# A change to a kernel

A Trainium2 kernel in Tile for eight cores. Each change is traced through the code before it is run; then its result is given, and at the end why.

## The inputs

From the reference program:

~~~python
kernel_name = 'mk_xattn_ffn_d1_seqx_r4_c6fb13'
~~~

The reference program's inputs, by name, type and shape, before any split over the cores:

~~~text
x: bfloat16 [4, 512, 256]
ctx_1024: bfloat16 [4, 1024, 256]
L0_xattn_Wq: bfloat16 [256, 256]
L0_xattn_bq: bfloat16 [256]
L0_xattn_Wo: bfloat16 [256, 256]
L0_xattn_bo: bfloat16 [256]
L0_ffn_wg1: bfloat16 [256, 64]
L0_ffn_bg1: bfloat16 [64]
L0_ffn_wg2: bfloat16 [64, 40]
L0_ffn_bg2: bfloat16 [40]
L0_ffn_We: bfloat16 [20, 256, 256]
L0_ffn_be: bfloat16 [20, 256]
~~~

## The kernel

This version passes the check below.

~~~python
from contextlib import ExitStack
import concourse.bass as bass
import concourse.tile as tile
from concourse import mybir
BF = mybir.dt.bfloat16
F32 = mybir.dt.float32
AF = mybir.ActivationFunctionType
OP = mybir.AluOpType
ET = mybir.EngineType
E = 20
def input_shard_spec():
    return {
        "x": (("core_a", "core_b"), None, None),
        "ctx_1024": (("core_a", "core_b"), None, None),
        "L0_xattn_Wq": ("hbm", None),
        "L0_xattn_bq": ("hbm",),
    }
def kernel(tc, ins, outs):
    nc = tc.nc
    ins = {k: v[tuple(slice(None) for _ in v.shape)] for k, v in ins.items()}
    x, ctx = ins["x"], ins["ctx_1024"]
    out = outs[0]
    with ExitStack() as es:
        cp = es.enter_context(tc.sbuf_pool(name="const", bufs=1))
        wp = es.enter_context(tc.sbuf_pool(name="work", bufs=2))
        pp = es.enter_context(tc.sbuf_pool(name="pexp", bufs=4))
        ps_o = es.enter_context(tc.psum_pool(name="ps_o", bufs=1))
        ps_t = es.enter_context(tc.psum_pool(name="ps_t", bufs=1))
        ps_e = es.enter_context(tc.psum_pool(name="ps_e", bufs=2))
        ps_s_stack = es.enter_context(ExitStack())
        ps_s = ps_s_stack.enter_context(tc.psum_pool(name="ps_s", bufs=2))
        es.enter_context(tc.manual_schedule(engines={ET.PE, ET.Activation, ET.DVE, ET.Pool, ET.SP}))
        V, A, P, T = nc.vector, nc.scalar, nc.gpsimd, nc.tensor
        x_sb = cp.tile([128, 4, 256], BF, name="x_sb")
        wq_sb = cp.tile([128, 256], BF, name="wq_sb")
        ctx_sb = cp.tile([128, 8, 256], BF, name="ctx_sb")
        cr = ctx[0].rearrange("(p n) d -> p n d", n=8)
        wo_sb = cp.tile([128, 2, 256], BF, name="wo_sb")
        xo_sb = cp.tile([128, 2, 256], BF, name="xo_sb")
        we_sb = cp.tile([128, E, 2, 256], BF, name="we_sb")
        wer = ins["L0_ffn_We"].rearrange("e (p k) o -> p e k o", k=2)
        bq_c = cp.tile([128, 1], BF, name="bq_c")
        bo_b = cp.tile([128, 256], BF, name="bo_b")
        wg1_sb = cp.tile([128, 2, 128], BF, name="wg1_sb")
        bg1_c = cp.tile([128, 1], BF, name="bg1_c")
        wg2_sb = cp.tile([128, E], BF, name="wg2_sb")
        bg2_b = cp.tile([128, E], BF, name="bg2_b")
        be_sb = cp.tile([128, 256], BF, name="be_sb")
        ident = cp.tile([128, 128], BF, name="ident")
        msk = cp.tile([128, 8], F32, name="msk")
        vt = cp.tile([128, 8, 8, 18], BF, name="vt")
        eps = cp.tile([128, 1], F32, name="eps")
        c128 = cp.tile([128, 128], BF, name="c128")
        gbp = [cp.tile([128, 128], BF, name=f"gbp{c}") for c in range(2)]
        A.preload_act_table_set("natural_log_exp_and_others")
        xr = x[0].rearrange("(p n) d -> p n d", n=4)
        nc.sync.dma_start(out=x_sb[:, 0:2], in_=xr[:, 0:2])
        nc.scalar.dma_start(out=x_sb[:, 2:4], in_=xr[:, 2:4])
        nc.scalar.dma_start(out=wq_sb[:], in_=ins["L0_xattn_Wq"])
        nc.sync.dma_start(out=ctx_sb[:, 0:4], in_=cr[:, 0:4])
        nc.scalar.dma_start(out=ctx_sb[:, 4:8], in_=cr[:, 4:8])
        nc.sync.dma_start(out=bq_c[:], in_=ins["L0_xattn_bq"].unsqueeze(1))
        nc.sync.dma_start(out=wo_sb[:], in_=ins["L0_xattn_Wo"].rearrange("(n p) d -> p n d", p=128))
        warm = cp.tile([128, 512], BF, name="warm")
        V.memset(warm[:], 0.0)
        V.memset(eps[:], 1e-5)
        V.memset(c128[:], 1.0 / 128)
        P.memset(ident[:], 1.0)
        P.affine_select(out=ident[:], in_=ident[:], pattern=[[1, 128]], base=0, channel_multiplier=-1,
                        compare_op=OP.is_equal, fill=0.0)
        P.memset(msk[:], 1.0)
        P.affine_select(out=msk[:], in_=msk[:], pattern=[[-16, 8]], base=0,
                        channel_multiplier=1, compare_op=OP.is_ge, fill=0.0)
        P.affine_select(out=msk[:], in_=msk[:], pattern=[[16, 8]], base=15,
                        channel_multiplier=-1, compare_op=OP.is_ge, fill=0.0)
        P.memset(vt[:, :, :, 16:18], 1.0)
        hmask = cp.tile([128, 128], BF, name="hmask")
        P.tensor_copy(out=hmask[:].rearrange("p (h e) -> p h e", e=16), in_=msk[:].unsqueeze(2).broadcast_to([128, 8, 16]))
        mhalf = cp.tile([128, 1], F32, name="mhalf")
        P.memset(mhalf[:], -0.5)
        P.memset(wg1_sb[:], 0.0)
        P.memset(wg2_sb[:], 0.0)
        P.memset(be_sb[:], 0.0)
        P.memset(bg1_c[:], 0.0)
        for c in range(2):
            P.memset(gbp[c][:], 0.0)
        nc.sync.dma_start(out=bo_b[:], in_=ins["L0_xattn_bo"].unsqueeze(0).broadcast_to([128, 256]))
        pid = nc.sync.partition_id()
        nc.sync.dma_start(out=xo_sb[:],
                          in_=x[0].rearrange("(u c p) d -> p u c d", u=2, p=128)[:, bass.ds(pid % 2, 1)])
        nc.sync.dma_start(out=wg1_sb[:, :, 0:64], in_=ins["L0_ffn_wg1"].rearrange("(p k) h -> p k h", k=2))
        nc.sync.dma_start(out=bg1_c[0:64], in_=ins["L0_ffn_bg1"].unsqueeze(1))
        nc.sync.dma_start(out=wg2_sb[0:64], in_=ins["L0_ffn_wg2"][:, 0:E])
        nc.sync.dma_start(out=bg2_b[:], in_=ins["L0_ffn_bg2"][0:E].unsqueeze(0).broadcast_to([128, E]))
        nc.sync.dma_start(out=be_sb[0:E], in_=ins["L0_ffn_be"][:, :])
        for i in range(4):
            nc.sync.dma_start(out=we_sb[:, 5 * i:5 * i + 5], in_=wer[:, 5 * i:5 * i + 5])
        pwarm = [ps_s.tile([128, 512], F32, name="s") for _ in range(2)]
        for i in range(6):
            T.matmul(pwarm[i % 2][:], warm[:, 0:128], warm[:], start=True, stop=True)
        wqT = cp.tile([128, 2, 128], BF, name="wqT")
        ctxT = cp.tile([128, 2, 1024], BF, name="ctxT")
        kT = cp.tile([128, 1024], BF, name="kT")
        bq_f = cp.tile([128, 1], F32, name="bq_f")
        bqm = cp.tile([128, 1], F32, name="bqm")
        xn = cp.tile([128, 4, 256], BF, name="xn")
        xnT = [cp.tile([128, 2, 256], BF, name=f"xnT{a}") for a in range(2)]
        qT = cp.tile([128, 512], BF, name="qT")
        qp = cp.tile([128, 8, 512], BF, name="qp")
        st = wp.tile([128, 4, 6], F32, name="st")
        mv = wp.tile([128, 4, 2], F32, name="mv")
        lnv = wp.tile([128, 4], F32, name="lnv")
        r1 = wp.tile([128, 4], F32, name="r1")
        pcs = {}
        def ctx_tp(hf):
            pc = ps_e.tile([128, 2, 512], BF, name="pe")
            for n in range(4 * hf, 4 * hf + 4):
                for k in range(2):
                    T.transpose(pc[:, k, (n % 4) * 128:(n % 4 + 1) * 128], ctx_sb[:, n, k * 128:(k + 1) * 128],
                                ident[:])
            pcs[hf] = pc
        def ctx_ev(hf):
            A.copy(out=ctxT[:, :, hf * 512:(hf + 1) * 512], in_=pcs[hf][:])
        def k_half(hf):
            pk = ps_o.tile([128, 512], F32, name="po")
            for k in range(2):
                T.matmul(pk[:], wqT[:, k], ctxT[:, k, hf * 512:(hf + 1) * 512], start=k == 0, stop=k == 1)
            A.activation(out=kT[:, hf * 512:(hf + 1) * 512], in_=pk[:], func=AF.Identity, bias=bq_f[:])
        def v_half(hf):
            pv = ps_t.tile([128, 4, 128], BF, name="pt")
            for n in range(4):
                T.transpose(pv[:, n], kT[:, (4 * hf + n) * 128:(4 * hf + n + 1) * 128], ident[:])
            V.tensor_copy(out=vt[:, 4 * hf:4 * hf + 4, :, 0:16], in_=pv[:].rearrange("p n (h e) -> p n h e", e=16))
        pt = ps_t.tile([128, 2, 128], BF, name="pt")
        for k in range(2):
            T.transpose(pt[:, k], wq_sb[:, k * 128:(k + 1) * 128], ident[:])
        A.copy(out=wqT[:], in_=pt[:])
        px = [ps_s.tile([128, 2, 256], BF, name="s") for _ in range(2)]
        for n in range(4):
            V.bn_stats(out=st[:, n], in_=x_sb[:, n])
        for n in range(4):
            V.bn_aggr(out=mv[:, n], in_=st[:, n])
        ctx_tp(0)
        A.activation(out=lnv[:], in_=mv[:, :, 1], func=AF.Ln, bias=eps[:])
        A.activation(out=r1[:], in_=lnv[:], func=AF.Exp, scale=-0.5)
        ctx_ev(0)
        V.tensor_copy(out=bq_f[:], in_=bq_c[:])
        V.tensor_tensor(out=bqm[:], in0=bq_f[:], in1=msk[:, 0:1], op=OP.mult)
        ctx_tp(1)
        ctx_ev(1)
        for n in range(4):
            V.tensor_scalar(out=xn[:, n], in0=x_sb[:, n], scalar1=mv[:, n, 0:1], scalar2=r1[:, n:n + 1],
                            op0=OP.subtract, op1=OP.mult)
            if n == 3:
                k_half(0)
            for k in range(2):
                T.transpose(px[n // 2][:, k, (n % 2) * 128:(n % 2 + 1) * 128], xn[:, n, k * 128:(k + 1) * 128],
                            ident[:])
            if n == 2:
                V.tensor_copy(out=xnT[0][:], in_=px[0][:])
        V.tensor_copy(out=xnT[1][:], in_=px[1][:])
        pq = [ps_s.tile([128, 256], F32, name="s") for _ in range(2)]
        for a in range(2):
            for k in range(2):
                T.matmul(pq[a][:], wqT[:, k], xnT[a][:, k], start=k == 0, stop=k == 1)
        V.tensor_scalar(out=qp[:, 0, 0:256], in0=pq[0][:], scalar1=bq_f[:], scalar2=msk[:, 0:1], op0=OP.add,
                        op1=OP.mult)
        A.activation(out=qp[:, 0, 256:512], in_=pq[1][:], func=AF.Identity, scale=msk[:, 0:1], bias=bqm[:])
        k_half(1)
        for a in range(2):
            V.tensor_scalar(out=qT[:, 256 * a:256 * a + 256], in0=pq[a][:], scalar1=bq_f[:], scalar2=None, op0=OP.add)
        stiles, ptiles, potiles = {}, {}, {}
        def S(u):
            h, kp = divmod(u, 4)
            s = ps_s.tile([128, 2, 512], F32, name="s")
            for g in range(2):
                kc = 2 * kp + g
                T.matmul(s[:, g], kT[:, kc * 128:(kc + 1) * 128], qp[:, h], start=True, stop=True)
            stiles[u] = s
        def EXP(u):
            p = pp.tile([128, 2, 512], BF, name="p")
            A.activation(out=p[:], in_=stiles.pop(u)[:], func=AF.Exp, scale=0.25)
            ptiles[u] = p
        def AV(u):
            h, kp = divmod(u, 4)
            if kp == 0:
                potiles[h] = ps_o.tile([128, 4, 17], F32, name="po")
            po, p = potiles[h], ptiles.pop(u)
            for g in range(2):
                for n in range(4):
                    T.matmul(po[:, n], p[:, g, n * 128:(n + 1) * 128], vt[:, 2 * kp + g, h, 0:17],
                             start=(kp == 0 and g == 0 and n == 0), stop=(kp == 3 and g == 1 and n == 3),
                             skip_group_check=True)
        att2 = cp.tile([128, 2, 9, 4, 16], BF, name="att")
        att = att2[:, 0]
        P.memset(att2[:, :, 8], 0.0)
        P.memset(att2[:, 1, 0:8], 0.0)
        sel = {}
        attT = [cp.tile([128, 2, 128], BF, name=f"attT{c}") for c in range(2)]
        def norm(h):
            po = potiles.pop(h)
            rz = wp.tile([128, 4], F32, name="rz")
            V.reciprocal(out=rz[:], in_=po[:, :, 16])
            V.tensor_tensor(out=att[:, h], in0=po[:, :, 0:16],
                            in1=rz[:].unsqueeze(2).broadcast_to([128, 4, 16]), op=OP.mult)
        def att_t(h, nh):
            pt = ps_t.tile([128, 128], BF, name="pt")
            src = att2[:].rearrange("p s h n d -> p (s h n d)")[:, bass.ds(sel["pe"] * 576 + 64 * h, 128)]
            T.transpose(pt[:], src, ident[:])
            for hh in range(nh):
                for jj in range(2):
                    src = pt[64 * hh:64 * hh + 64].rearrange("p (r a b) -> p b a r", a=2, b=2)[:, jj]
                    hl = (h + hh) % 4
                    V.tensor_copy(out=attT[h // 4][64 * jj:64 * jj + 64, :, 32 * hl:32 * hl + 32], in_=src)
        woT = cp.tile([128, 2, 256], BF, name="woT")
        bg1_f = cp.tile([128, 1], F32, name="bg1_f")
        y_bf = [cp.tile([128, 256], BF, name=f"y{c}") for c in range(2)]
        R = [dict(), dict()]
        def wo_t():
            pt = ps_t.tile([128, 2, 256], BF, name="pt")
            for a in range(2):
                for n in range(2):
                    T.transpose(pt[:, a, n * 128:(n + 1) * 128], wo_sb[:, n, 128 * a:128 * a + 128], ident[:])
            V.tensor_copy(out=woT[:], in_=pt[:])
        def late_consts():
            V.tensor_copy(out=bg1_f[:], in_=bg1_c[:])
        def pw_pre(c, pool, name):
            pw = pool.tile([128, 256], F32, name=name)
            T.matmul(pw[:], ident[:], xo_sb[:, c], start=True, stop=False, skip_group_check=True)
            T.matmul(pw[:], c128[:], bo_b[:], start=False, stop=False, skip_group_check=True)
            R[c]["pw"] = pw
        def wo(c):
            for a in range(2):
                T.matmul(R[c]["pw"][:], attT[c][:, a], woT[:, a], start=False, stop=a == 1, skip_group_check=True)
        def ln_stats(c):
            pw = R[c]["pw"]
            st2 = wp.tile([128, 6], F32, name="st2")
            mv2 = wp.tile([128, 2], F32, name="mv2")
            V.bn_stats(out=st2[:], in_=pw[:])
            V.bn_aggr(out=mv2[:], in_=st2[:])
            r2 = wp.tile([128, 1], F32, name="r2")
            if c == 0:
                ve = wp.tile([128, 1], F32, name="ve")
                V.tensor_scalar(out=ve[:], in0=mv2[:, 1:2], scalar1=1e-5, scalar2=None, op0=OP.add)
                P.tensor_tensor(out=r2[:], in0=ve[:], in1=mhalf[:], op=OP.pow)
            else:
                lv2 = wp.tile([128, 1], F32, name="lv2")
                A.activation(out=lv2[:], in_=mv2[:, 1:2], func=AF.Ln, bias=eps[:])
                A.activation(out=r2[:], in_=lv2[:], func=AF.Exp, scale=-0.5)
            R[c].update(mv=mv2, r2=r2)
        def ln_apply(c):
            xf = wp.tile([128, 256], BF, name="xf")
            V.tensor_scalar(out=xf[:], in0=R[c]["pw"][:], scalar1=R[c]["mv"][:, 0:1], scalar2=R[c]["r2"][:],
                            op0=OP.subtract, op1=OP.mult)
            R[c]["xf"] = xf
        def x1_copy(c):
            x1 = cp.tile([128, 256], F32, name=f"x1{c}")
            if c == 0:
                V.tensor_copy(out=x1[:], in_=R[c]["pw"][:])
            else:
                A.copy(out=x1[:], in_=R[c]["pw"][:])
            R[c]["x1"] = x1
        def xf_t(c):
            pt = ps_t.tile([128, 2, 128], BF, name="pt")
            xfr = R[c]["xf"][:].rearrange("p (a k) -> p k a", k=2)
            for k in range(2):
                T.transpose(pt[:, k], xfr[:, k], ident[:])
            xfT = cp.tile([128, 2, 128], BF, name=f"xfT{c}")
            V.tensor_copy(out=xfT[:], in_=pt[:])
            R[c]["xfT"] = xfT
        def h_mm(c):
            ph = ps_t.tile([128, 128], F32, name="pt")
            for k in range(2):
                T.matmul(ph[:], wg1_sb[:, k], R[c]["xfT"][:, k], start=k == 0, stop=k == 1)
            R[c]["ph"] = ph
        def gelu(c):
            gT = wp.tile([128, 128], BF, name="gT")
            A.activation(out=gT[:], in_=R[c]["ph"][:], func=AF.Gelu, bias=bg1_f[:])
            R[c]["gT"] = gT
        def logits(c):
            pl = ps_t.tile([128, E], F32, name="pt")
            T.matmul(pl[:], c128[:], bg2_b[:], start=True, stop=False)
            T.matmul(pl[:], R[c]["gT"][:], wg2_sb[:], start=False, stop=True)
            m8 = wp.tile([128, 8], F32, name="m8")
            V.max(out=m8[:], in_=pl[:])
            nm_ = wp.tile([128, 1], F32, name="nm")
            V.tensor_scalar(out=nm_[:], in0=m8[:, 0:1], scalar1=(-1.0 if c == 0 else -0.5), scalar2=None, op0=OP.mult)
            mk = wp.tile([128, E], F32, name="mk")
            V.tensor_scalar(out=mk[:], in0=pl[:], scalar1=m8[:, 1:2], scalar2=None, op0=OP.is_ge)
            R[c].update(pl=pl, m8=m8, nm=nm_, mk=mk)
        def sm_exp(c):
            ex = wp.tile([128, E], F32, name="ex")
            es_ = wp.tile([128, 1], F32, name="es")
            A.activation(out=ex[:], in_=R[c]["pl"][:], func=AF.Exp, bias=R[c]["nm"][:], accum_out=es_[:])
            R[c].update(ex=ex, es=es_)
        def sm_tanh(c):
            tn = wp.tile([128, E], F32, name="tn")
            A.activation(out=tn[:], in_=R[c]["pl"][:], func=AF.Tanh, scale=0.5, bias=R[c]["nm"][:])
            om = wp.tile([128, E], F32, name="om")
            V.tensor_scalar(out=om[:], in0=tn[:], scalar1=-1.0, scalar2=1.0, op0=OP.mult, op1=OP.add)
            V.reciprocal(out=om[:], in_=om[:])
            ex = wp.tile([128, E], F32, name="ex")
            es_ = wp.tile([128, 1], F32, name="es")
            V.scalar_tensor_tensor(out=ex[:], in0=tn[:], scalar=1.0, in1=om[:], op0=OP.add, op1=OP.mult,
                                   accum_out=es_[:])
            R[c].update(ex=ex, es=es_)
        def gates(c):
            r = R[c]
            rs = wp.tile([128, 1], F32, name="rs")
            V.reciprocal(out=rs[:], in_=r["es"][:])
            gt = wp.tile([128, E], F32, name="gt")
            V.scalar_tensor_tensor(out=gt[:], in0=r["ex"][:], scalar=rs[:], in1=r["mk"][:], op0=OP.mult, op1=OP.mult)
            r.update(gt=gt)
        def gb_copy(c):
            V.tensor_copy(out=gbp[c][:, 0:E], in_=R[c]["gt"][:])
        def gb_t(c):
            pt = ps_t.tile([128, 128], BF, name="pt")
            T.transpose(pt[:], gbp[c][:], ident[:])
            gbT = wp.tile([128, 128], BF, name="gbT")
            V.tensor_copy(out=gbT[:], in_=pt[:])
            R[c]["gbT"] = gbT
        U = [cp.tile([128, E, 256], BF, name=f"U{c}") for c in range(2)]
        acc = [cp.tile([128, 256], F32, name=f"acc{i}") for i in range(3)]
        py = {}
        def ex_mm(c, e2, pool, nm):
            pe = pool.tile([128, 512], F32, name=nm)
            for k in range(2):
                T.matmul(pe[:], R[c]["xfT"][:, k], we_sb[:, 2 * e2:2 * e2 + 2, k], start=k == 0, stop=k == 1)
            return pe
        def ev_plain(c, e2, pe, eng):
            dst = U[c][:, 2 * e2:2 * e2 + 2].rearrange("p e o -> p (e o)")
            if eng is A:
                A.copy(out=dst, in_=pe[:])
            else:
                V.tensor_copy(out=dst, in_=pe[:])
        def ev_gated(c, e2, pe):
            for j in range(2):
                e = 2 * e2 + j
                A.activation(out=U[c][:, e], in_=pe[:, 256 * j:256 * j + 256], func=AF.Copy,
                             scale=R[c]["gt"][:, e:e + 1])
        def stt(c, e, src, dst, add):
            V.scalar_tensor_tensor(out=dst, in0=src, scalar=R[c]["gt"][:, e:e + 1], in1=add, op0=OP.mult, op1=OP.add)
        def add_in(c, es_, lhs):
            for e in es_:
                T.matmul(py[c][:], lhs(e), U[c][:, e], start=False, stop=False, skip_group_check=True)
        def be_in(c):
            t = ps_o.tile([128, 256], F32, name="po")
            T.matmul(t[:], R[c]["gbT"][:], be_sb[:], start=True, stop=False, skip_group_check=True)
            py[c] = t
        first = [True, True]
        def sttA(src, e):
            i = e % 2
            if i == 1 and first[1]:
                V.tensor_scalar(out=acc[1][:], in0=src, scalar1=R[0]["gt"][:, e:e + 1], scalar2=None, op0=OP.mult)
            else:
                stt(0, e, src, acc[i][:], R[0]["x1"][:] if i == 0 and first[0] else acc[i][:])
            first[i] = False
        def exA_evac(e2):
            ev_plain(0, e2, ex_mm(0, e2, ps_e, "pe"), V)
        def exA_U(e2):
            for j in range(2):
                sttA(U[0][:, 2 * e2 + j], 2 * e2 + j)
        def exA_gated(e2):
            pe = ex_mm(0, e2, ps_e, "pe")
            for j in range(2):
                sttA(pe[:, 256 * j:256 * j + 256], 2 * e2 + j)
        def qp_mask(h):
            V.tensor_scalar(out=qp[:, h], in0=qT[:], scalar1=msk[:, h:h + 1], scalar2=None, op0=OP.mult)
        sq = cp.tile([128, 3, 512], BF, name="sq")
        nrm = cp.tile([128, 3], F32, name="nrm")
        flag = cp.tile([128, 1], mybir.dt.int32, name="flag")
        def g_sq(i):
            src = qT[:] if i == 0 else kT[:, 512 * i - 512:512 * i]
            P.tensor_tensor(out=sq[:, i], in0=src, in1=src, op=OP.mult)
            P.tensor_scalar(out=sq[:, i], in0=sq[:, i], scalar1=1e30, scalar2=None, op0=OP.min)
        def g_mm(i):
            ps = ps_e.tile([128, 512], F32, name="pe")
            T.matmul(ps[:], hmask[:], sq[:, i], start=True, stop=True)
            V.reduce_max(out=nrm[:, i:i + 1], in_=ps[:], axis=mybir.AxisListType.X)
        def g_flag():
            k2 = wp.tile([128, 1], F32, name="k2")
            V.tensor_tensor(out=k2[:], in0=nrm[:, 1:2], in1=nrm[:, 2:3], op=OP.max)
            b1 = wp.tile([128, 1], F32, name="b1")
            V.tensor_tensor(out=b1[:], in0=nrm[:, 0:1], in1=k2[:], op=OP.mult)
            V.tensor_scalar(out=b1[:], in0=b1[:], scalar1=65536.0, scalar2=None, op0=OP.is_gt)
            bad = wp.tile([128, 1], BF, name="bad")
            V.scalar_tensor_tensor(out=bad[:], in0=k2[:], scalar=1e8, in1=b1[:], op0=OP.is_gt, op1=OP.max)
            ps = ps_e.tile([128, 1], F32, name="pe")
            T.matmul(ps[:], c128[:], bad[:], start=True, stop=True)
            V.tensor_scalar(out=flag[:], in0=ps[:], scalar1=0.0, scalar2=None, op0=OP.is_gt)
        def guard():
            fl = nc.values_load(flag[0:1, 0:1], min_val=0, max_val=1,
                                skip_runtime_bounds_check_because="the flag is a comparison result, 0 or 1")
            sel["pe"] = fl
            with tc.If(fl != 0, preferred_fallthrough_block=False):
                with tc.For_i(0, 32, 1) as i:
                    mx = wp.tile([128, 2], F32, name="mx")
                    sc = [ps_e.tile([128, 512], F32, name="pe") for _ in range(2)]
                    for a in range(2):
                        T.matmul(sc[a][:], qp[:].rearrange("p h q -> p (h q)")[:, bass.ds(i * 128, 128)],
                                 kT[:, 512 * a:512 * a + 512], start=True, stop=True)
                        V.reduce_max(out=mx[:, a:a + 1], in_=sc[a][:], axis=mybir.AxisListType.X)
                    nmx = wp.tile([128, 1], F32, name="nmx")
                    V.tensor_tensor(out=nmx[:], in0=mx[:, 0:1], in1=mx[:, 1:2], op=OP.max)
                    V.tensor_scalar(out=nmx[:], in0=nmx[:], scalar1=-0.25, scalar2=None, op0=OP.mult)
                    ep = wp.tile([128, 8, 128], BF, name="ep")
                    for a in range(2):
                        A.activation(out=ep[:, 4 * a:4 * a + 4].rearrange("p c k -> p (c k)"), in_=sc[a][:],
                                     func=AF.Exp, scale=0.25, bias=nmx[:])
                    pt = ps_t.tile([128, 8, 128], BF, name="pt")
                    for kc in range(8):
                        T.transpose(pt[:, kc], ep[:, kc], ident[:])
                    eT = wp.tile([128, 8, 128], BF, name="eT")
                    V.tensor_copy(out=eT[:], in_=pt[:])
                    vh = wp.tile([128, 8, 17], BF, name="vh")
                    V.tensor_copy(out=vh[:], in_=vt[:].rearrange("p c h e -> p c (h e)")[:, :, bass.ds((i // 4) * 18, 17)])
                    o = ps_e.tile([128, 17], F32, name="pe")
                    for kc in range(8):
                        T.matmul(o[:], eT[:, kc], vh[:, kc], start=kc == 0, stop=kc == 7)
                    rz = wp.tile([128, 1], F32, name="rzs")
                    V.reciprocal(out=rz[:], in_=o[:, 16:17])
                    V.tensor_scalar(out=att2[:].rearrange("p s h n d -> p (s h n d)")[:, bass.ds(i * 16 + 576, 16)],
                                    in0=o[:, 0:16], scalar1=rz[:], scalar2=None, op0=OP.mult)
        fill = {u: [] for u in range(32)}
        pre = {u: [] for u in range(32)}
        def at(u, f, *a):
            fill[u].append(lambda: f(*a))
        for h in range(2, 8):
            at(h - 2, qp_mask, h)
        at(1, g_sq, 0)
        at(1, g_sq, 1)
        at(1, g_sq, 2)
        at(3, wo_t)
        at(4, g_mm, 0)
        at(5, g_mm, 1)
        at(6, g_mm, 2)
        at(7, g_flag)
        at(5, late_consts)
        at(13, guard)
        at(14, att_t, 0, 2)
        at(16, att_t, 2, 2)
        at(17, pw_pre, 0, ps_t, "pt")
        at(18, wo, 0)
        at(18, ln_stats, 0)
        at(18, ln_apply, 0)
        at(18, x1_copy, 0)
        at(20, xf_t, 0)
        pre[21].append(lambda: h_mm(0))
        at(21, lambda: A.preload_act_table_set("gelu_and_others"))
        at(21, gelu, 0)
        at(21, lambda: A.preload_act_table_set("natural_log_exp_and_others"))
        at(21, exA_evac, 0)
        at(21, exA_evac, 1)
        at(21, logits, 0)
        at(21, exA_evac, 2)
        at(21, exA_evac, 3)
        at(22, sm_exp, 0)
        at(22, gates, 0)
        at(22, gb_copy, 0)
        at(23, gb_t, 0)
        at(23, exA_gated, 4)
        at(24, exA_U, 0)
        at(24, att_t, 4, 2)
        at(25, exA_gated, 5)
        at(26, exA_U, 1)
        at(27, exA_gated, 6)
        at(28, att_t, 6, 1)
        at(28, exA_U, 2)
        at(29, exA_gated, 7)
        S(0)
        v_half(0)
        S(1)
        v_half(1)
        qp_mask(1)
        for u in range(32):
            EXP(u)
            for f in pre[u]:
                f()
            if u + 2 < 32:
                S(u + 2)
            AV(u)
            if u % 4 == 3:
                norm(u // 4)
            for f in fill[u]:
                f()
        ps_s_stack.close()
        ps_w = es.enter_context(tc.psum_pool(name="ps_w", bufs=1, reuse_waits="tile"))
        ps_x = es.enter_context(tc.psum_pool(name="ps_x", bufs=3, reuse_waits="tile"))
        p8 = ex_mm(0, 8, ps_e, "pe")
        ev_gated(0, 8, p8)
        p9 = ex_mm(0, 9, ps_e, "pe")
        ev_gated(0, 9, p9)
        pw_pre(1, ps_w, "pw")
        att_t(7, 1)
        sttA(U[0][:, 6], 6)
        wo(1)
        ln_stats(1)
        A.preload_act_table_set("gelu_and_others")
        sttA(U[0][:, 7], 7)
        ln_apply(1)
        x1_copy(1)
        be_in(0)
        add_in(0, range(16, 20), lambda e: ident[:])
        xf_t(1)
        h_mm(1)
        gelu(1)
        B = {}
        def mmB(e2, pool=None):
            B[e2] = ex_mm(1, e2, pool or ps_x, "pe" if pool else "px")
        V.tensor_tensor(out=acc[2][:], in0=acc[0][:], in1=acc[1][:], op=OP.add)
        mmB(0)
        ev_plain(1, 0, B[0], A)
        logits(1)
        mmB(1)
        sm_tanh(1)
        ev_plain(1, 1, B[1], A)
        V.tensor_tensor(out=y_bf[0][:], in0=acc[2][:], in1=py[0][:], op=OP.add)
        mmB(2)
        ev_plain(1, 2, B[2], A)
        mmB(3, ps_e)
        ev_plain(1, 3, B[3], A)
        mmB(4, ps_e)
        gates(1)
        gb_copy(1)
        ev_gated(1, 4, B[4])
        mmB(5)
        ev_gated(1, 5, B[5])
        mmB(6)
        D = cp.tile([128, 8, 128], BF, name="D")
        for e in range(8):
            V.tensor_scalar(out=D[:, e], in0=ident[:], scalar1=R[1]["gt"][:, e:e + 1], scalar2=None, op0=OP.mult)
        accB = cp.tile([128, 256], F32, name="accB")
        def sttB(e2):
            for j in range(2):
                e = 2 * e2 + j
                stt(1, e, B[e2][:, 256 * j:256 * j + 256], accB[:], R[1]["x1"][:] if e == 12 else accB[:])
        mmB(7)
        ev_gated(1, 7, B[7])
        gb_t(1)
        sttB(6)
        mmB(8)
        sttB(8)
        mmB(9, ps_e)
        ev_gated(1, 9, B[9])
        be_in(1)
        add_in(1, range(0, 8), lambda e: D[:, e])
        add_in(1, (8, 9, 10, 11, 14, 15, 18, 19), lambda e: ident[:])
        V.tensor_tensor(out=y_bf[1][:], in0=accB[:], in1=py[1][:], op=OP.add)
        ev = cp.tile([128, 2, 8, 256], BF, name="ev")
        ov = out[:, :, :].rearrange("b s d -> (b s) d").rearrange("(r n p) d -> p n r d", r=8, p=128)
        with tc.collective(replica_groups=[list(range(8))], shared_outs=[ev[:]], sems=2) as cc:
            for c in range(2):
                cc.remote_dma_broadcast_einops(ev[:, c], y_bf[c][:], remote_sem=cc.sems[c], repeat="R p f -> S p R f")
            for c in range(2):
                cc.wait_inc(cc.sems[c], 16, acquire=[ev[:, c]])
                nc.sync.dma_start(out=ov[:, c], in_=ev[:, c])
~~~

## The check

Each version is built for the chip and then run in the instruction-level simulator with its race detector on. The run must end, and the outputs must be finite and agree with the reference within bounds. A version can fail by a data race, a semaphore race, a deadlock, NaN or inf, wrong values, a read of memory that it has not written, or a refusal by the build. The simulator fills memory that was never written with NaN and refuses most reads of bytes that still belong to an earlier tile. Tile gives a tile its slot at its first write; tiles of one tag take their slots in the order in which the code first writes them, while other ready work may be reordered; a deadlock over slots is found when the kernel is built.

## Change 1, to the kernel above

~~~diff
--- before.py
+++ after.py
@@ -1,3 +1,4 @@
+import math
 from contextlib import ExitStack
 import concourse.bass as bass
 import concourse.tile as tile
@@ -170,6 +171,11 @@
         for a in range(2):
             V.tensor_scalar(out=qT[:, 256 * a:256 * a + 256], in0=pq[a][:], scalar1=bq_f[:], scalar2=None, op0=OP.add)
         stiles, ptiles, potiles = {}, {}, {}
+        OFF = {1, 2, 3, 4, 5}
+        ebase = cp.tile([128, 1], F32, name="ebase")
+        P.memset(ebase[:], math.exp(0.25))
+        units = [u for u in range(32) if not (u // 4 in OFF and u % 4 == 3)]
+        hp = es.enter_context(tc.sbuf_pool(name="half", bufs=4))
         def S(u):
             h, kp = divmod(u, 4)
             s = ps_s.tile([128, 2, 512], F32, name="s")
@@ -181,6 +187,19 @@
             p = pp.tile([128, 2, 512], BF, name="p")
             A.activation(out=p[:], in_=stiles.pop(u)[:], func=AF.Exp, scale=0.25)
             ptiles[u] = p
+        def S_half(h, kc):
+            s = ps_e.tile([128, 512], F32, name="pe")
+            T.matmul(s[:], kT[:, kc * 128:(kc + 1) * 128], qp[:, h], start=True, stop=True)
+            sc = hp.tile([128, 512], F32, name="sc")
+            V.tensor_copy(out=sc[:], in_=s[:])
+            p = hp.tile([128, 512], BF, name="ph")
+            P.tensor_tensor(out=p[:], in0=ebase[:].broadcast_to([128, 512]), in1=sc[:], op=OP.pow)
+            ptiles[h, kc] = p
+        def AV_half(h, kc):
+            po, p = potiles[h], ptiles.pop((h, kc))
+            for n in range(4):
+                T.matmul(po[:, n], p[:, n * 128:(n + 1) * 128], vt[:, kc, h, 0:17],
+                         start=False, stop=kc == 7 and n == 3, skip_group_check=True)
         def AV(u):
             h, kp = divmod(u, 4)
             if kp == 0:
@@ -371,10 +390,10 @@
         flag = cp.tile([128, 1], mybir.dt.int32, name="flag")
         def g_sq(i):
             src = qT[:] if i == 0 else kT[:, 512 * i - 512:512 * i]
-            P.tensor_tensor(out=sq[:, i], in0=src, in1=src, op=OP.mult)
-            P.tensor_scalar(out=sq[:, i], in0=sq[:, i], scalar1=1e30, scalar2=None, op0=OP.min)
+            V.tensor_scalar(out=sq[:, i], in0=src, scalar1=1e9, scalar2=-1e9, op0=OP.min, op1=OP.max)
+            V.tensor_tensor(out=sq[:, i], in0=sq[:, i], in1=sq[:, i], op=OP.mult)
         def g_mm(i):
-            ps = ps_e.tile([128, 512], F32, name="pe")
+            ps = ps_t.tile([128, 512], F32, name="pt")
             T.matmul(ps[:], hmask[:], sq[:, i], start=True, stop=True)
             V.reduce_max(out=nrm[:, i:i + 1], in_=ps[:], axis=mybir.AxisListType.X)
         def g_flag():
@@ -383,10 +402,12 @@
             b1 = wp.tile([128, 1], F32, name="b1")
             V.tensor_tensor(out=b1[:], in0=nrm[:, 0:1], in1=k2[:], op=OP.mult)
             V.tensor_scalar(out=b1[:], in0=b1[:], scalar1=65536.0, scalar2=None, op0=OP.is_gt)
-            bad = wp.tile([128, 1], BF, name="bad")
+            bad = cp.tile([128, 1], BF, name="bad")
             V.scalar_tensor_tensor(out=bad[:], in0=k2[:], scalar=1e8, in1=b1[:], op0=OP.is_gt, op1=OP.max)
-            ps = ps_e.tile([128, 1], F32, name="pe")
-            T.matmul(ps[:], c128[:], bad[:], start=True, stop=True)
+            R[0]["bad"] = bad
+        def g_flag2():
+            ps = ps_t.tile([128, 1], F32, name="pt")
+            T.matmul(ps[:], c128[:], R[0]["bad"][:], start=True, stop=True)
             V.tensor_scalar(out=flag[:], in0=ps[:], scalar1=0.0, scalar2=None, op0=OP.is_gt)
         def guard():
             fl = nc.values_load(flag[0:1, 0:1], min_val=0, max_val=1,
@@ -425,16 +446,24 @@
         pre = {u: [] for u in range(32)}
         def at(u, f, *a):
             fill[u].append(lambda: f(*a))
-        for h in range(2, 8):
-            at(h - 2, qp_mask, h)
-        at(1, g_sq, 0)
-        at(1, g_sq, 1)
-        at(1, g_sq, 2)
+        for h in sorted(OFF):
+            at(4 * h - 4, S_half, h, 6)
+            at(4 * h - 3, S_half, h, 7)
+        at(1, qp_mask, 2)
+        at(2, qp_mask, 3)
+        at(4, g_sq, 0)
+        at(4, g_mm, 0)
+        at(5, g_sq, 1)
+        at(6, g_mm, 1)
+        at(6, g_sq, 2)
+        at(7, g_mm, 2)
+        at(7, qp_mask, 4)
+        at(8, g_flag)
+        at(8, qp_mask, 5)
+        at(9, qp_mask, 6)
+        at(10, g_flag2)
+        at(10, qp_mask, 7)
         at(3, wo_t)
-        at(4, g_mm, 0)
-        at(5, g_mm, 1)
-        at(6, g_mm, 2)
-        at(7, g_flag)
         at(5, late_consts)
         at(13, guard)
         at(14, att_t, 0, 2)
@@ -472,17 +501,25 @@
         S(1)
         v_half(1)
         qp_mask(1)
-        for u in range(32):
+        for i, u in enumerate(units):
             EXP(u)
             for f in pre[u]:
                 f()
-            if u + 2 < 32:
-                S(u + 2)
+            if i + 2 < len(units):
+                S(units[i + 2])
             AV(u)
-            if u % 4 == 3:
-                norm(u // 4)
+            h, kp = divmod(u, 4)
+            if h in OFF and kp == 2:
+                AV_half(h, 6)
+                AV_half(h, 7)
+                norm(h)
+            elif kp == 3:
+                norm(h)
             for f in fill[u]:
                 f()
+            if h in OFF and kp == 2:
+                for f in pre[u + 1] + fill[u + 1]:
+                    f()
         ps_s_stack.close()
         ps_w = es.enter_context(tc.psum_pool(name="ps_w", bufs=1, reuse_waits="tile"))
         ps_x = es.enter_context(tc.psum_pool(name="ps_x", bufs=3, reuse_waits="tile"))
~~~

### Trace

1. The hunks in order.
 - `import math`.
 - `OFF`, `ebase` [128,1] F32, `units`, and an SBUF pool `half` with bufs=4.
 - `S_half` and `AV_half`: PSUM tag "pe", SBUF tags "sc" (F32, 2048 B) and "ph" (BF, 1024 B), and `potiles`.
 - `g_sq` moves from Pool to Vector with a clamp. `g_mm` moves from "pe" to "pt".
 - `g_flag` is split. `bad` moves to the const pool, and `g_flag2` uses "pt".
 - The fill table is redrawn.
 - The main loop runs over `units`, skipping u = 7, 11, 15, 19, 23, with their fills run early.

2. Key coverage per head. For h=1, `AV` runs at u=4,5,6, covering kc 0..5. `AV_half(1,6)` and `AV_half(1,7)` add kc 6 and 7. The accumulation begins at `kp == 0 and g == 0 and n == 0`, and the halves use `start=False`. The halves' columns were already written by the earlier matmuls of the same head, so they add, as the Trainium skill's PSUM page states for set bits. `stop` falls at `kc == 7 and n == 3`. Heads 0, 6 and 7 keep all four units. Column 16, the sum, gets the same eight blocks, so numerator and denominator agree.

3. Is the power equal to the exponential? The base is `math.exp(0.25)`, so base**s = exp(0.25 s), the same as `func=AF.Exp, scale=0.25`. The base is positive, so a negative s gives no NaN. Rounding the base to fp32 shifts the result by about s times 6e-8, below bf16 rounding. Operands: `sc` is copied by Vector out of PSUM to SBUF, so Pool touches only SBUF. Pool already runs `op=OP.pow` on tensors in `ln_stats(0)`. The step-0 `broadcast_to` has the form that `norm` uses for an input, and `ebase` is memset on Pool before the first `S_half`.

4. Does any `S` or `S_half` read an unwritten `qp[:, h]`? Units run 0..6, 8, 9, 10, 12, 13, 14, 16 and so on.
 - `S_half(1,·)` at 0 and 1: `qp_mask(1)` stands before the loop. `S(4)` is issued in trip u=2, also later.
 - Head 2: mask in fill[1]; `S_half` at 4 and 5, `S(8)` in trip u=5.
 - Head 3: mask in fill[2]; `S_half` at 8 and 9.
 - Head 4: mask in fill[7], which is run at u=6; `S_half` at 12, `S(16)` at u=13.
 - Head 5: mask at 8; `S_half` at 16, `S(20)` at u=17.
 - Head 6: mask at 9; `S(24)` at u=21. Head 7: mask at 10; `S(28)` at u=26.
 
 Every write precedes its read. `guard` in fill[13] reads all of `qp`, whose last head is written in fill[10].

5. Slots of "ph" and "sc", four each. Heads 1 and 2 take slots 0..3 at u = 0, 1, 4, 5. `AV_half(1,·)` at u=6 frees two. Head 3 at 8 and 9 takes those. `AV_half(2,·)` at u=10 frees the next two, and head 4 follows at 12 and 13. `AV_half(3,·)` comes at u=14, head 5 at 16 and 17. At most four are live, and each reuse waits on a reader earlier in the tensor queue. "sc" is freed by Pool's power.

6. Can the queues form a cycle, given that each engine keeps code order? At u=6 the tensor engine's `AV_half(1,6)` needs Pool's power from fill[0], which needs Vector's copy, which needs the matmul in fill[0]. All stand earlier on their queues. Vector's `norm(1)` then waits on those matmuls. In fill[8], Pool's power needs the slot read at u=6. Every edge points backward, so there is no cycle.

7. PSUM tags. "pe" has two banks: each `S_half` tile is drained by its own Vector copy. The two context tiles went through `ctx_ev` earlier. Inside `guard`, "pe" comes after `S_half(4,7)`, since the S_half entries are appended to fill[13] first; head 5 at 16 and 17 comes after the guarded block. The next users are `exA_evac` at 21. "pt" has one bank: `wo_t` at 3, `g_mm` at 4, 6 and 7, `g_flag2` at 10, and `att_t` at 14 and 16 each have readers right behind them. `pw_pre(0)` at 17 holds the bank until `x1_copy` at 18, while fill[17]'s `S_half(5,7)` uses "pe". Nothing requests "pt" in between.

8. The guard statistics. `sq` is now clamped to ±1e9 and squared, about 1e18; sixteen of them give about 1.6e19, and the product of two sums is about 2.6e38, below the fp32 maximum. `g_sq(i)` comes before `g_mm(i)`: both in fill[4] in that order, then 5 before 6, then 6 before 7. `nrm` has all three columns before `g_flag` in fill[8]; `bad` is written there, and the flag in fill[10] comes before `values_load` in fill[13]. Each uses a named tile, so dependencies are tracked.

9. Do skipped units lose work? `for f in pre[u + 1] + fill[u + 1]` runs the lists 7, 11, 15, 19 and 23 just after 6, 10, 14, 18 and 22. fill[23] has `gb_t`, after `gb_copy` in fill[22]. `att_t(0,2)` in fill[14] has heads 0 and 1; `att_t(2,2)` at 16 has `norm(3)` from u=14; `att_t(4,2)` at 24 has `norm(5)` from u=22. None is early.

10. Names and pools. The loop's `i`, `h` and `kp` are not captured by the deferred functions; `S_half`, `qp_mask` and `att_t` take `h` as an argument. `R` exists before `g_flag` is called. The `half` pool adds 4*(2048+1024) = 12288 bytes per partition, against const tiles of roughly 100 KiB and about 208 KiB usable. `ps_s_stack.close()` frees PSUM while the SBUF pool `half` stays open; they are different memories, and `ps_s` is still the last PSUM pool opened.

11. Values that live across the conditional: head 3's and head 4's "ph" tiles are written before `guard` and read after it. The guarded body never names the `half` pool, and existing `p` tiles cross it the same way with tracked dependencies.

12. No fault is found. The riskiest new access is `AV_half` reading "ph" produced by Pool from a four-slot ring. It is closed by the order of step 5, where `AV_half(h, 7)` precedes the `S_half` two heads later. The forecast is a pass, with residual doubt over the wide Pool power with a broadcast input.

Verdict before the run: it passes the check (chance of passing: 82 in 100).

### Result

The version passed the check.

## Why change 1 passed

A near version deadlocked:

~~~text
concourse.bass_interp.DeadlockException: Deadlock detected!
Tile ph_580 (needed by I-581, InstTensorTensor from kernel.py::196) is waiting for a slot of tag 'ph' (without tag= or offset=, a tile's tag is its name) of pool 'half' (bufs=3); all of that tag's slots are held by ph_485, ph_512, ph_561.
If the tiles on a line above must be live at the same time, raise bufs= for their tag or give some of them another tag.
Core 0, ins I-583, InstTensorLoad from kernel.py::413 deadlocked waiting for instruction I-581, InstTensorTensor from kernel.py::196 to start in instruction I-583
[cut]
~~~

From that version to this one:

~~~diff
--- before.py
+++ after.py
@@ -176,5 +176,5 @@
         P.memset(ebase[:], math.exp(0.25))
         units = [u for u in range(32) if not (u // 4 in OFF and u % 4 == 3)]
-        hp = es.enter_context(tc.sbuf_pool(name="half", bufs=3))
+        hp = es.enter_context(tc.sbuf_pool(name="half", bufs=4))
         def S(u):
             h, kp = divmod(u, 4)
~~~

The pass rests on four slots for tag 'ph' at the guard. `S_half(4, 6)` runs in fill[12]. `S_half(4, 7)` is placed in fill[13] ahead of `guard`, because the loop over `sorted(OFF)` fills the lists first. The readers of head 3, `AV_half(3, 6)` and `AV_half(3, 7)`, come in trip u=14, after the guard. Four 'ph' tiles are therefore live when the guard begins: (3,6), (3,7), (4,6) and (4,7).

With bufs=3 the fourth has no slot. The message says so: the power I-581 waits for tile ph_580, ph_485, ph_512 and ph_561 hold all slots, and I-583, an `InstTensorLoad`, waits for I-581 to start. Likely these three are (3,6), (3,7) and (4,6), and I-583 is Pool's load for `values_load`, queued behind the power. `AV_half(3, 6)` stands behind the block on the tensor engine, and so do `AV_half(3, 7)` and `AV_half(4, 6)`, the other matmul sets that would free a slot. Since the run deadlocked, the tensor engine did not get past the block while that load waited; the printed part of the message does not show this link. The cycle closes.

The line `hp = es.enter_context(tc.sbuf_pool(name="half", bufs=4))` gives the fourth tile its slot, so Pool reaches the load. The slot rule comes from the message and the check's text; the placement comes from the code.

The trace in hindsight. The forecast was right. Step 5 decided it: "At most four are live" fits four slots exactly, with head 4 at 12 and 13 and head 3 read at u=14. Steps 5 and 11 held the parts but did not join them: the guard between the fourth write and the first freeing read is what makes three slots fatal.

Step 11 is false in "existing `p` tiles cross it the same way". In each trip `AV(u)` pops the `p` tile before the fills run, so none is unread at the guard; the `s` tiles of units 14 and 16 cross it.

The pass settles, for the simulator, the doubt over the wide Pool power with a broadcast input. Its behaviour on a chip is not run.

To carry over. When each engine keeps code order and tiles of a small ring are written before a conditional block and read after it, count those live at the block's entry, including any written in the same trip just ahead of it: the ring must hold them all, since a later read cannot free a slot for a write that the block's load waits behind.
